# Tail of the last batch: final adjacency product by column halves, with the matching residual sum and layer-norm statistics

A Trainium2 kernel in raw Bass, reviewed for correctness before it was run.

## The reference

~~~python
import numpy as np
import jax
import jax.numpy as jnp
def _softmax(x, axis=-1):
    return jax.nn.softmax(x, axis=axis)
def _gelu(x):
    return jax.nn.gelu(x, approximate=True)
def _silu(x):
    return jax.nn.silu(x)
def _sigmoid(x):
    return jax.nn.sigmoid(x)
def _layernorm(x, axis=-1, eps=1e-05):
    m = jnp.mean(x, axis=axis, keepdims=True)
    v = jnp.var(x, axis=axis, keepdims=True)
    return (x - m) / jnp.sqrt(v + eps)
def _scatter_add(tgt, idx, src, axis=0):
    return tgt.at[idx].add(src)
def _segment_sum(src, seg, n):
    return jax.ops.segment_sum(src, seg, n)
kernel_name = 'mk_adj_resnorm_d2_adj_r2_34768e'
def setup_inputs(seed: int=0):
    np.random.seed(seed)
    _w = jnp.asarray
    def _rec_inputs():
        import jax
        import jax.numpy as jnp
        _gk = jax.random.key(seed)
        x = -0.0003929 + 0.9999 * jax.random.normal(jax.random.fold_in(_gk, 1), (16, 512, 256), jnp.float32)
        _w = (1.0 + jnp.arange(512, dtype=jnp.float32)) ** (-0.5)
        _w = _w / _w.mean()
        _pij = jnp.clip(0.00390625 * _w[:, None] * _w[None, :], 0.0, 1.0)
        _a = jax.random.uniform(jax.random.fold_in(_gk, 2), (16, 512, 512)) < _pij
        _a = jnp.logical_or(_a, jnp.eye(512, dtype=bool))
        _af = _a.astype(jnp.float32)
        _af = _af * jax.random.uniform(jax.random.fold_in(_gk, 3), (16, 512, 512), jnp.float32, 0.05, 1)
        adj = _af
        return (x, adj)
    x, adj = _rec_inputs()
    def _L0_gnn_setup():
        import jax, jax.numpy as jnp
        import numpy as np
        B, N, C_IN, C_OUT = (8, 2048, 256, 256)
        key = jax.random.key(seed)
        k1, k2, k3, k4 = jax.random.split(key, 4)
        node_features = jax.random.normal(k1, (B, N, C_IN), dtype=jnp.float32)
        adj_matrix = jax.random.uniform(k2, (B, N, N), dtype=jnp.float32)
        W = jax.random.normal(k3, (C_IN, C_OUT), dtype=jnp.float32) / np.sqrt(C_IN)
        b = jax.random.normal(k4, (C_OUT,), dtype=jnp.float32) * 0.01
        return {'node_features': node_features, 'adj_matrix': adj_matrix, 'W': W, 'b': b}
    _L0_gnn_all = _L0_gnn_setup()
    _L0_gnn_in = {k: v for k, v in _L0_gnn_all.items() if k in ('W', 'b')}
    del _L0_gnn_all
    def _L1_gnn_setup():
        import jax, jax.numpy as jnp
        import numpy as np
        B, N, F_IN, F_HID, F_OUT = (32, 512, 256, 256, 256)
        def _gcn_layer(x, adj, W, b):
            support = jnp.einsum('bnf,fh->bnh', x, W)
            return jnp.einsum('bnm,bmh->bnh', adj, support) + b
        key = jax.random.key(seed)
        ks = jax.random.split(key, 8)
        def xavier(k, fan_in, fan_out):
            bound = float(np.sqrt(6.0 / (fan_in + fan_out)))
            return jax.random.uniform(k, (fan_in, fan_out), jnp.float32, -bound, bound)
        return {'batch_graph': jax.random.normal(ks[0], (B, N, F_IN), jnp.float32), 'adj': jax.random.uniform(ks[1], (B, N, N), jnp.float32), 'W1': xavier(ks[2], F_IN, F_HID), 'b1': jnp.zeros((F_HID,), jnp.float32), 'W2': xavier(ks[3], F_HID, F_HID), 'b2': jnp.zeros((F_HID,), jnp.float32), 'W3': xavier(ks[4], F_HID, F_OUT), 'b3': jnp.zeros((F_OUT,), jnp.float32)}
    _L1_gnn_all = _L1_gnn_setup()
    _L1_gnn_in = {k: v for k, v in _L1_gnn_all.items() if k in ('W1', 'b1', 'W2', 'b2', 'W3', 'b3')}
    del _L1_gnn_all
    return {'x': x, 'adj': adj, 'L0_gnn_W': _L0_gnn_in['W'], 'L0_gnn_b': _L0_gnn_in['b'], 'L1_gnn_W1': _L1_gnn_in['W1'], 'L1_gnn_b1': _L1_gnn_in['b1'], 'L1_gnn_W2': _L1_gnn_in['W2'], 'L1_gnn_b2': _L1_gnn_in['b2'], 'L1_gnn_W3': _L1_gnn_in['W3'], 'L1_gnn_b3': _L1_gnn_in['b3']}
def reference(x, adj, L0_gnn_W, L0_gnn_b, L1_gnn_W1, L1_gnn_b1, L1_gnn_W2, L1_gnn_b2, L1_gnn_W3, L1_gnn_b3):
    import jax
    import jax.numpy as jnp
    def _L0_gnn_ref(node_features, adj_matrix, W, b):
        import jax, jax.numpy as jnp
        import numpy as np
        B, N, C_IN, C_OUT = (8, 2048, 256, 256)
        num_neighbours = adj_matrix.sum(axis=-1, keepdims=True)
        h = jnp.einsum('bni,io->bno', node_features, W) + b
        h = jnp.einsum('bnm,bmo->bno', adj_matrix, h)
        return h / num_neighbours
    def _L1_gnn_ref(batch_graph, adj, W1, b1, W2, b2, W3, b3):
        import jax, jax.numpy as jnp
        import numpy as np
        B, N, F_IN, F_HID, F_OUT = (32, 512, 256, 256, 256)
        def _gcn_layer(x, adj, W, b):
            support = jnp.einsum('bnf,fh->bnh', x, W)
            return jnp.einsum('bnm,bmh->bnh', adj, support) + b
        x = jax.nn.relu(_gcn_layer(batch_graph, adj, W1, b1))
        x = jax.nn.relu(_gcn_layer(x, adj, W2, b2))
        out = _gcn_layer(x, adj, W3, b3)
        return out
    x = _layernorm(x + _L0_gnn_ref(x, adj, L0_gnn_W, L0_gnn_b), axis=-1)
    x = _layernorm(x + _L1_gnn_ref(x, adj, L1_gnn_W1, L1_gnn_b1, L1_gnn_W2, L1_gnn_b2, L1_gnn_W3, L1_gnn_b3), axis=-1)
    return x
_drawn_inputs = setup_inputs
def setup_inputs(seed=0):
    import zlib
    import numpy as np
    out = dict(_drawn_inputs(seed))
    spreads = {'L1_gnn_b1': (0.0, 0.1), 'L1_gnn_b2': (0.0, 0.1), 'L1_gnn_b3': (0.0, 0.1)}
    factors = {'L0_gnn_b': 4.781}
    for name, (base, spread) in spreads.items():
        noise = np.random.default_rng([zlib.crc32(name.encode()), seed]).standard_normal(out[name].shape)
        drawn = base * np.exp(spread * noise) if base else spread * noise
        out[name] = jnp.asarray(drawn.astype(out[name].dtype))
    for name, factor in factors.items():
        out[name] = (out[name] * factor).astype(out[name].dtype)
    return out
~~~

## The kernel before

This version passed the check below.

Parts that the change does not touch are left out, as marked.

~~~python
from contextlib import ExitStack
import concourse.bass as bass
from concourse import mybir
ALU = mybir.AluOpType
ACT = mybir.ActivationFunctionType
F32 = mybir.dt.float32
F32R = mybir.dt.float32r
P = 128
RING = 3
DMA = 16
EPS = 1e-5
ONES = 2
H_ROW = 320
WARM = 18
def build(nc, xT, x, adjT, adj, w0, w123, b03, b12, out):
    NB = x.shape[0]
    T = x.shape[2]
    F = x.shape[3]
    KF = F // P
    N = T * P
    TURNS = (NB - 1) // RING
    assert NB == TURNS * RING + 1
    with ExitStack() as ctx:
        def sb(name, shape, dt):
            return ctx.enter_context(nc.sbuf_tensor(name, shape, dt))
        def sem(name):
            return ctx.enter_context(nc.semaphore(name))
        xT_raw = sb("xT_raw", [P, T, F], F32)
        x_raw = sb("x_raw", [P, T, F], F32)
        adj_raw = sb("adj_raw", [P, T, N], F32)
        adj_rows = sb("adj_rows", [P, T, N], F32)
        w_raw = sb("w_raw", [P, 4, KF, F], F32)
        b03_all = sb("b03_all", [P, 2 * F], F32)
        b0_all, b3_all = b03_all[:, 0:F], b03_all[:, F:2 * F]
        b12_col = sb("b12_col", [P, 16], F32)
        b1_col, b2_col = b12_col[:, 0:KF], b12_col[:, KF:2 * KF]
        zeros = sb("zeros", [P, F], F32R)
        eps_col = sb("eps_col", [P, 1], F32)
        sqrt_eps = sb("sqrt_eps", [P, 1], F32)
        def pair(name, shape):
            return sb(name + "_hi", shape, F32R), sb(name + "_lo", shape, F32R)
        w_both = sb("w_both", [P, 4, KF, 2, F], F32R)
        w_hi, w_lo = w_both[:, :, :, 0, :], w_both[:, :, :, 1, :]
        adj_hi, adj_lo = pair("adj", [P, RING, T, N])
        x1_hi, x1_lo = pair("x1", [P, T, F])
        s2_hi, s2_lo = pair("s2", [P, T, F])
        inv_rows = sb("inv_rows", [P, T], F32)
        std1 = sb("std1", [P, T], F32)
        xT_hi, xT_lo = pair("xT", [P, T, F])
        g_hi, g_lo = pair("g", [P, KF, N])
        x2_hi, x2_lo = pair("x2", [P, KF, N])
        x3_hi, x3_lo = pair("x3", [P, KF, N])
        s3_hi, s3_lo = pair("s3", [P, T, F])
        h_hi, h_lo = pair("h", [P, T, H_ROW])
        h_half = sb("h_half", [P, F], F32)
        s3_half = sb("s3_half", [P, F], F32)
        xb = sb("xb", [P, T, F], F32)
        v1 = sb("v1", [P, T, F], F32)
        x1 = sb("x1", [P, T, F], F32)
        x1b = sb("x1b", [P, RING, T, F], F32)
        v2 = sb("v2", [P, T, F], F32)
        y = sb("y", [P, T, F], F32)
        rows = sb("rows", [P, T], F32)
        stats1 = sb("stats1", [P, T, 6], F32)
        stats2 = sb("stats2", [P, T, 6], F32)
        moments1 = sb("moments1", [P, T, 2], F32)
        moments2 = sb("moments2", [P, T, 2], F32)
        std2 = sb("std2", [P, T], F32)
        rstd1 = sb("rstd1", [P, T], F32)
        shift1 = sb("shift1", [P, T], F32)
        rstd2 = sb("rstd2", [P, T], F32)
        bank_b = [ctx.enter_context(nc.psum_tensor(f"bank_b{j}", [P, 512], F32)) for j in range(T)]
        bank_a = [ctx.enter_context(nc.psum_tensor(f"bank_a{j}", [P, 512], F32)) for j in range(T)]
        w0_loaded = sem("w0_loaded")
        w123_loaded = sem("w123_loaded")
        b03_loaded = sem("b03_loaded")
        b12_loaded = sem("b12_loaded")
        xT1_loaded = sem("xT1_loaded")
        xT_loaded = sem("xT_loaded")
        x_loaded = sem("x_loaded")
        adj_loaded = [sem(f"adj_half{n}_loaded") for n in range(2)]
        adj1_loaded = [sem(f"adj1_half{n}_loaded") for n in range(2)]
        adj_tile_split = [[sem(f"adj{i}_tile{k}_split") for k in range(T)] for i in range(2)]
        x1_tile_split = [sem(f"x1_tile{k}_split") for k in range(T)]
        shift1_ready = sem("shift1_ready")
        x1_loaded = sem("x1_loaded")
        rows_loaded = sem("rows_loaded")
        rows_ready = sem("rows_ready")
        inv_rows_ready = sem("inv_rows_ready")
        stored = sem("stored")
        eps_set = sem("eps_set")
        zeros_set = sem("zeros_set")
        ones_set = sem("ones_set")
        w_hi_ready = sem("w_hi_ready")
        w123_split = [sem(f"w{n}_split") for n in range(1, 4)]
        w0_hi_ready = sem("w0_hi_ready")
        w0_split = sem("w0_split")
        xT_hi_ready = sem("xT_hi_ready")
        xT_split = sem("xT_split")
        adj_hi_ready = sem("adj_hi_ready")
        adj_split = sem("adj_split")
        xb_ready = sem("xb_ready")
        p0_done = sem("p0_done")
        p1_done = sem("p1_done")
        p2_done = sem("p2_done")
        p3_done = sem("p3_done")
        p4_done = sem("p4_done")
        p5_done = sem("p5_done")
        p6_done = sem("p6_done")
        p7_done = sem("p7_done")
        h_joined = sem("h_joined")
        s3_joined = sem("s3_joined")
# ... lines 113 to 134 left out
        s3_hi_ready = sem("s3_hi_ready")
        s3_split = sem("s3_split")
        v2_ready = sem("v2_ready")
        stats2_ready = sem("stats2_ready")
        moments2_ready = sem("moments2_ready")
        std2_ready = sem("std2_ready")
        rstd2_ready = sem("rstd2_ready")
# ... lines 142 to 145 left out
        def out_of(batch):
            return v1 if batch is LAST else y
        def before(batch, n=1):
            return batch[0], batch[1] - n
        def slot(batch):
            return batch[1] % RING
        FIRST, LAST = (0, 0), (TURNS - 1, RING)
        second = before(FIRST, -1)
        def three_passes(pe, acc, st, mv, start, stop):
            pe.matmul(acc, st[0], mv[0], start=start, stop=False)
            pe.matmul(acc, st[0], mv[1], start=False, stop=False)
            return pe.matmul(acc, st[1], mv[0], start=False, stop=stop)
        adj1_raw = adj_rows
        xT1_raw, x1_raw = y, v2
        def bank_g(batch):
            return bank_b[0:2] if batch is FIRST else bank_a[2:4]
# ... lines 162 to 170 left out
        def _(sp):
            sp.sem_inc(stored, DMA)
            def half_of(half, n):
                return slice(half * n // 2, (half + 1) * n // 2)
            sp.sem_inc(rows_ready, 2 * T)
# ... lines 176 to 183 left out
            def load(i, adj_free, rows_free):
                for half in range(2):
                    tiles = half_of(half, T)
                    adj_free(half)
                    sp.dma_start(adj_raw[:, tiles, :], adjT[i, :, tiles, :]).then_inc(adj_loaded[half], DMA)
                sp.wait_ge(xT_split, i * 2)
                sp.dma_start(xT_raw[:, :, :], xT[i]).then_inc(xT_loaded, DMA)
# ... lines 191 to 193 left out
                sp.dma_start(adj_rows[:, :, :], adj[i]).then_inc(rows_loaded, DMA)
            def third_adj_free(half):
                for k in range(half * T // 2, (half + 1) * T // 2):
                    sp.wait_ge(adj_tile_split[0][k], 1)
# ... lines 198 to 203 left out
            with sp.Fori(3, NB) as i:
                load(i, lambda half: sp.wait_ge(adj_split, (i - 3) * T + (half + 1) * T // 2),
                     lambda: sp.wait_ge(rows_ready, i * T))
                sp.wait_ge(y_ready, (i - 1) * T)
# ... lines 208 to 215 left out
        def _(pe):
            def xw_product(done, bank, st, n, ready, side_by_side=False):
                for j in range(T):
                    ready(j)
                    for k in range(KF):
# ... lines 221 to 225 left out
                        else:
                            mm = three_passes(pe, bank[j][:, 0:F], (hi, lo), mv, k == 0, k == KF - 1)
                    mm.then_inc(done, 1)
            def columns(t):
                return lambda k, j: t[:, k, j * P:(j + 1) * P]
            def features(t):
                return lambda k, j: t[:, j, k * P:(k + 1) * P]
            def p0(nxt, reader, read, banks=bank_b):
                def ready(j):
                    if j % (T // 2) == 0:
# ... lines 236 to 244 left out
            def p0_first():
                for j in range(T):
                    half = j // (T // 2)
                    pe.wait_ge(xT_hi_ready, half + 1)
                    for k in range(KF):
                        pe.matmul(bank_b[j][:, 0:F], features(xT_hi)(k, j), w_hi[:, 0, k, :], start=k == 0, stop=False)
                    pe.wait_ge(w0_split, 1)
                    for k in range(KF):
                        pe.matmul(bank_b[j][:, 0:F], features(xT_hi)(k, j), w_lo[:, 0, k, :], start=False, stop=False)
                    pe.wait_ge(xT_split, half + 1)
                    for k in range(KF):
                        mm = pe.matmul(bank_b[j][:, 0:F], features(xT_lo)(k, j), w_hi[:, 0, k, :],
                                       start=False, stop=k == KF - 1)
                    mm.then_inc(p0_done, 1)
            def p1_first(tiles):
                for k in range(T):
                    pe.wait_ge(h_split, max(k + 1, len(tiles)))
                    pe.wait_ge(adj_tile_split[0][k], 1)
                    for j in tiles:
                        cols = slice(j * P, (j + 1) * P)
                        mm = three_passes(pe, bank_b[j][:, 0:F + ONES],
                                          (adj_hi[:, 0, k, cols], adj_lo[:, 0, k, cols]),
                                          (h_hi[:, k, 0:F + ONES], h_lo[:, k, 0:F + ONES]), k == 0, k == T - 1)
                        if k == T - 1:
                            mm.then_inc(p1_done, 1)
            def p2_first(tiles):
                for k in tiles:
                    pe.wait_ge(x1_tile_split[k], 1)
                    for f in range(KF):
                        cols = slice(f * P, (f + 1) * P)
                        mm = three_passes(pe, bank_g(FIRST)[f][:, :], (x1_hi[:, k, cols], x1_lo[:, k, cols]),
                                          (adj_hi[:, 0, k, :], adj_lo[:, 0, k, :]), k == 0, k == T - 1)
                        if k == T - 1:
                            mm.then_inc(p2_done, 1)
            def p1(new, tiles=range(T)):
                if new is not second:
                    pe.wait_ge(h_split, at(new, T, T))
                    pe.wait_ge(adj_split, at(new, T, -T))
                s = slot(new)
                width = F + ONES if new is second else F
                for j in tiles:
                    cols = slice(j * P, (j + 1) * P)
                    for k in range(T):
                        if new is second and j == 0:
                            pe.wait_ge(h_split, at(new, T, k + 1))
                            pe.wait_ge(adj_tile_split[1][k], 1)
                        mm = three_passes(pe, bank_v1(new)[j][:, 0:width],
                                          (adj_hi[:, s, k, cols], adj_lo[:, s, k, cols]),
                                          (h_hi[:, k, 0:width], h_lo[:, k, 0:width]), k == 0, k == T - 1)
                    mm.then_inc(p1_done, 1)
            def adj_product_T(batch, done, banks, st, split):
                s = slot(batch)
                for f in range(KF):
                    cols = slice(f * P, (f + 1) * P)
                    for k in range(T):
                        if f == 0:
                            pe.wait_ge(split, at(batch, T, k + 1))
                        mm = three_passes(pe, banks[f][:, :], (st[0][:, k, cols], st[1][:, k, cols]),
                                          (adj_hi[:, s, k, :], adj_lo[:, s, k, :]), k == 0, k == T - 1)
                    mm.then_inc(done, 1)
            def p2(new):
                adj_product_T(new, p2_done, bank_a[2:4], (x1_hi, x1_lo), x1_split)
            def p3(new):
                pe.wait_ge(g_split, at(new, KF, KF))
                for f in range(KF):
                    cols = slice(f * P, (f + 1) * P)
                    for side in (slice(0, N // 2), slice(N // 2, N)):
                        for k in range(KF):
                            mm = three_passes(pe, bank_x2(new)[f][:, side],
                                              (w_hi[:, 1, k, cols], w_lo[:, 1, k, cols]),
                                              (g_hi[:, k, side], g_lo[:, k, side]), k == 0, k == KF - 1)
                    mm.then_inc(p3_done, 1)
            def p4(old):
                pe.wait_ge(x2_split, at(old, KF, KF))
                xw_product(p4_done, bank_s2(old), (columns(x2_hi), columns(x2_lo)), 2, lambda j: None)
            def p5(old):
                adj_product_T(old, p5_done, bank_a[0:2], (s2_hi, s2_lo), s2_split)
            def p6(old, reader, read):
                def ready(j):
                    pe.wait_ge(reader, at(read, T, j + 1))
                pe.wait_ge(x3_split, at(old, KF, KF))
                xw_product(p6_done, bank_b, (columns(x3_hi), columns(x3_lo)), 3, ready, side_by_side=True)
            def p6_last(old):
                for k in range(KF):
                    pe.wait_ge(x3_split, at(LAST, KF, k + 1))
                    for j in range(T):
                        cols = slice(j * P, (j + 1) * P)
                        if k == 0 and j < T // 2:
                            pe.wait_ge(v2_ready, at(old, T, j + 1))
                        mm = three_passes(pe, bank_b[j][:, 0:F], (x3_hi[:, k, cols], x3_lo[:, k, cols]),
                                          (w_hi[:, 3, k, :], w_lo[:, 3, k, :]), k == 0, k == KF - 1)
                        if k == KF - 1:
                            mm.then_inc(p6_done, 1)
            def p7(old, tiles=range(T), banks=bank_b):
                if old is not LAST:
                    pe.wait_ge(s3_split, at(old, T, T))
                hi, lo = (s3_last_hi, s3_last_lo) if old is LAST else (s3_hi, s3_lo)
                s = slot(old)
                for j in tiles:
                    cols = slice(j * P, (j + 1) * P)
                    for k in range(T):
                        if old is LAST and j == 0:
                            pe.wait_ge(s3_split, at(old, T, k + 1))
                        mm = three_passes(pe, banks[j][:, 0:F],
                                          (adj_hi[:, s, k, cols], adj_lo[:, s, k, cols]),
                                          (hi[:, k, :], lo[:, k, :]), k == 0, k == T - 1)
                    mm.then_inc(p7_done, 1)
            def step(new):
                old, nxt = before(new), before(new, -1)
                p5(old)
                p2(new)
                p6(old, v1_ready, new)
                p3(new)
                p7(old)
                p0(nxt, v2_ready, old)
                p4(new)
                p1(nxt)
            warm_up()
            pe.wait_ge(w0_hi_ready, 1)
            p0_first()
            pe.wait_ge(ones_set, 2 * T)
            p1_first(range(0, T // 2))
            for j in range(T // 2, T):
                p1_first(range(j, j + 1))
            p0(second, None, None, bank_a)
            p2_first(range(0, T))
            p1(second, range(0, 1))
            pe.wait_ge(w123_split[0], 1)
            p3(FIRST)
            p1(second, range(1, 3))
            pe.wait_ge(w123_split[1], 1)
            p4(FIRST)
            p1(second, range(3, T))
            pe.wait_ge(w123_split[2], 1)
            with pe.Fori(0, TURNS - 1) as turn:
                for r in range(1, RING + 1):
                    step((turn, r))
            for r in range(1, RING):
                step((TURNS - 1, r))
            old = before(LAST)
            p5(old)
            p2(LAST)
            p6(old, v1_ready, LAST)
            p3(LAST)
            p7(old, range(0, 2))
            p4(LAST)
            p5(LAST)
            p7(old, range(2, 3), bank_a)
            p6_last(old)
            p7(old, range(3, T), bank_a)
            p7(LAST)
        @block.scalar
        def _(act):
            def copy_hi(dst, src):
                return act.activation(dst, src, ACT.Copy)
            def split_w(n):
                act.wait_ge(w123_loaded, DMA)
                copy_hi(w_hi[:, n, :, :], w_raw[:, n, :, :]).then_inc(w_hi_ready, 1)
            def split_xT(nxt, half):
                tiles = slice(half * T // 2, (half + 1) * T // 2)
                if nxt is second:
                    act.wait_ge(xT1_loaded, DMA)
                elif nxt is FIRST:
                    act.wait_ge(xT_loaded, DMA)
                else:
                    act.wait_ge(xT_loaded, at(nxt, DMA, 0))
                if nxt is not FIRST:
                    act.wait_ge(p0_done, at(nxt, T, 0))
                raw = xT1_raw if nxt is second else xT_raw
                copy_hi(xT_hi[:, tiles, :], raw[:, tiles, :]).then_inc(xT_hi_ready, 1)
            def split_adj(nxt, k):
                if k % (T // 2) == 0:
                    if nxt is FIRST:
                        act.wait_ge(adj_loaded[k // (T // 2)], DMA)
                    elif nxt is second:
                        act.wait_ge(adj1_loaded[k // (T // 2)], DMA)
                    else:
                        act.wait_ge(adj_loaded[k // (T // 2)], at(nxt, DMA, 0))
                raw = adj1_raw if nxt is second else adj_raw
                copy_hi(adj_hi[:, slot(nxt), k, :], raw[:, k, :]).then_inc(adj_hi_ready, 1)
            def row_sum(nxt, j):
                if j == 0:
                    act.wait_ge(rows_loaded, at(nxt, DMA, -DMA))
                act.activation(adj_rows[:, j, :], adj_rows[:, j, :], ACT.Copy,
                               accum_out=rows[:, j:j + 1]).then_inc(rows_ready, 1)
            def h(new, banks=bank_b, tiles=range(T)):
                for j in tiles:
                    if j == 0 and new is not FIRST and new is not second:
                        act.wait_ge(p0_done, at(new, T, 1))
                        act.activation(h_half[:, :], banks[0][:, F:2 * F], ACT.Copy).then_inc(h_second_half, 1)
                        act.wait_ge(h_joined, at(new, 1, -1))
                    else:
                        act.wait_ge(p0_done, at(new, T, j + 1))
                    copy_hi(h_hi[:, j, 0:F], banks[j][:, 0:F]).then_inc(h_hi_ready, 1)
            def s2(old, tiles=range(T)):
                for j in tiles:
                    act.wait_ge(p4_done, at(old, T, j + 1))
                    copy_hi(s2_hi[:, j, :], bank_s2(old)[j][:, 0:F]).then_inc(s2_hi_ready, 1)
            def s3(old):
                hi = s3_last_hi if old is LAST else s3_hi
                for j in range(T):
                    if j == 0 and old is not LAST:
                        act.wait_ge(p6_done, at(old, T, 1))
                        act.activation(s3_half[:, :], bank_b[0][:, F:2 * F], ACT.Copy).then_inc(s3_second_half, 1)
                        act.wait_ge(s3_joined, at(old, 1, 1))
                    else:
                        act.wait_ge(p6_done, at(old, T, j + 1))
                    copy_hi(hi[:, j, :], bank_b[j][:, 0:F]).then_inc(s3_hi_ready, 1)
            def std_1(new, j):
                act.wait_ge(moments1_ready, at(new, T, j + 1))
# ... lines 455 to 473 left out
            def g(new, f):
                act.wait_ge(p2_done, at(new, KF, f + 1))
                copy_hi(g_hi[:, f, :], bank_g(new)[f][:, :]).then_inc(g_hi_ready, 1)
            def relu_split(done, batch, f, bank, bias, hi, ready):
                act.wait_ge(done, at(batch, KF, f + 1))
                act.activation(hi[:, f, :], bank[:, :], ACT.Relu, bias=bias[:, f:f + 1])
# ... lines 480 to 489 left out
            def norm2(old, tiles=range(T), nxt=None):
                for j in tiles:
                    act.wait_ge(moments2_ready, at(old, T, j + 1))
                    act.activation(std2[:, j:j + 1], moments2[:, j, 1:2], ACT.Sqrt,
                                   bias=eps_col[:, :]).then_inc(std2_ready, 1)
# ... lines 495 to 574 left out
        def _(dve):
            def sub_hi(lo, full, hi):
                return dve.tensor_tensor(lo, full, hi.bitcast(F32), ALU.subtract)
            def split_xT(nxt, half):
                tiles = slice(half * T // 2, (half + 1) * T // 2)
                dve.wait_ge(xT_hi_ready, at(nxt, 2, half + 1))
                sub_hi(xT_lo[:, tiles, :], xT_raw[:, tiles, :], xT_hi[:, tiles, :]).then_inc(xT_split, 1)
            def split_adj_tile(i, k):
                dve.wait_ge(adj_hi_ready, i * T + k + 1)
                raw = adj1_raw if i else adj_raw
                sub_hi(adj_lo[:, i, k, :], raw[:, k, :], adj_hi[:, i, k, :]).then_inc(adj_tile_split[i][k], 1)
            def split_x1_tile(j):
                dve.wait_ge(x1_hi_ready, j + 1)
                dve.wait_ge(x1_ready, j + 1)
                sub_hi(x1_lo[:, j, :], x1[:, j, :], x1_hi[:, j, :]).then_inc(x1_tile_split[j], 1)
            def split_w(n):
                dve.wait_ge(w_hi_ready, n)
                sub_hi(w_lo[:, n, :, :], w_raw[:, n, :, :], w_hi[:, n, :, :]).then_inc(w123_split[n - 1], 1)
            def join(bank, half):
                return dve.tensor_tensor(bank[:, 0:F], bank[:, 0:F], half[:, :], ALU.add)
            def h(new, banks=bank_b, tiles=range(T)):
                if new is not FIRST and new is not second:
                    dve.wait_ge(h_second_half, at(new, 1, -1))
                    join(banks[0], h_half).then_inc(h_joined, 1)
                for j in tiles:
                    dve.wait_ge(h_hi_ready, at(new, T, j + 1))
                    sub_hi(h_lo[:, j, 0:F], banks[j][:, 0:F], h_hi[:, j, 0:F]).then_inc(h_split, 1)
            def s2(old, tiles=range(T)):
                for j in tiles:
                    dve.wait_ge(s2_hi_ready, at(old, T, j + 1))
                    sub_hi(s2_lo[:, j, :], bank_s2(old)[j][:, 0:F], s2_hi[:, j, :]).then_inc(s2_split, 1)
            def s3(old):
                hi, lo = (s3_last_hi, s3_last_lo) if old is LAST else (s3_hi, s3_lo)
                if old is not LAST:
                    dve.wait_ge(s3_second_half, at(old, 1, 1))
                    join(bank_b[0], s3_half).then_inc(s3_joined, 1)
                for j in range(T):
                    dve.wait_ge(s3_hi_ready, at(old, T, j + 1))
                    sub_hi(lo[:, j, :], bank_b[j][:, 0:F], hi[:, j, :]).then_inc(s3_split, 1)
            def norm1_early(new, turns=range(T + 2)):
                for j in turns:
                    a, b, c = j, j - 1, j - 2
                    if a < T:
# ... lines 618 to 621 left out
                        dve.scalar_tensor_tensor(v1[:, a, :], bank_v1(new)[a][:, 0:F], inv_rows[:, a:a + 1], xb[:, a, :],
                                                 ALU.mult, ALU.add).then_inc(v1_ready, 1)
                    if 0 <= b < T:
                        dve.wait_ge(std1_ready, at(new, T, b + 1))
                        dve.reciprocal(rstd1[:, b:b + 1], std1[:, b:b + 1]).then_inc(rstd1_ready, 1)
                        dve.wait_ge(rstd1_ready, at(new, T, b + 1))
                        if new is FIRST:
                            dve.tensor_scalar(shift1[:, b:b + 1], moments1[:, b, 0:1], rstd1[:, b:b + 1], -1.0,
                                              ALU.mult, ALU.mult).then_inc(shift1_ready, 1)
                        else:
                            dve.wait_ge(x1b_ready, at(new, T, b + 1 - T))
                            dve.tensor_scalar(x1[:, b, :], v1[:, b, :], moments1[:, b, 0:1], rstd1[:, b:b + 1],
                                              ALU.subtract, ALU.mult).then_inc(x1_ready, 1)
                    if a < T:
                        dve.wait_ge(v1_ready, at(new, T, a + 1))
                        dve.bn_stats(stats1[:, a, :], v1[:, a, :]).then_inc(stats1_ready, 1)
                    if 0 <= c < T and new is not FIRST:
                        dve.wait_ge(x1_hi_ready, at(new, T, c + 1))
                        sub_hi(x1_lo[:, c, :], x1[:, c, :], x1_hi[:, c, :]).then_inc(x1_split, 1)
                    if a < T:
                        dve.wait_ge(eps_set, 1)
                        dve.wait_ge(stats1_ready, at(new, T, a + 1))
                        dve.bn_aggr(moments1[:, a, :], stats1[:, a, :]).then_inc(moments1_ready, 1)
            def norm1(new):
                for j in range(T + 2):
# ... lines 647 to 655 left out
                    if a < T:
# ... lines 657 to 659 left out
                        dve.scalar_tensor_tensor(v1[:, a, :], bank_v1(new)[a][:, 0:F], inv_rows[:, a:a + 1], xb[:, a, :],
                                                 ALU.mult, ALU.add).then_inc(v1_ready, 1)
                    if 0 <= b < T:
                        dve.wait_ge(x1b_ready, at(new, T, b + 1 - T))
# ... lines 664 to 666 left out
                    if a < T:
                        dve.wait_ge(v1_ready, at(new, T, a + 1))
                        dve.bn_stats(stats1[:, a, :], v1[:, a, :]).then_inc(stats1_ready, 1)
                    if 0 <= c < T:
                        dve.wait_ge(x1_hi_ready, at(new, T, c + 1))
                        sub_hi(x1_lo[:, c, :], x1[:, c, :], x1_hi[:, c, :]).then_inc(x1_split, 1)
                    if a < T:
                        dve.wait_ge(eps_set, 1)
                        dve.wait_ge(stats1_ready, at(new, T, a + 1))
                        dve.bn_aggr(moments1[:, a, :], stats1[:, a, :]).then_inc(moments1_ready, 1)
            def g(new, f):
                dve.wait_ge(g_hi_ready, at(new, KF, f + 1))
                sub_hi(g_lo[:, f, :], bank_g(new)[f][:, :], g_hi[:, f, :]).then_inc(g_split, 1)
            def x2(new, f):
                dve.wait_ge(x2_hi_ready, at(new, KF, f + 1))
                sub_hi(x2_lo[:, f, :], bank_x2(new)[f][:, :], x2_hi[:, f, :]).then_inc(x2_split, 1)
            def x3(old, f):
                dve.wait_ge(x3_hi_ready, at(old, KF, f + 1))
                sub_hi(x3_lo[:, f, :], bank_a[f][:, :], x3_hi[:, f, :]).then_inc(x3_split, 1)
            def sum_v2(old, a, banks=bank_b):
                if a == 0:
                    dve.wait_ge(x1b_ready, at(old, T, T))
                dve.wait_ge(p7_done, at(old, T, a + 1))
                dve.tensor_tensor(v2[:, a, :], banks[a][:, 0:F], x1b[:, slot(old), a, :],
                                  ALU.add).then_inc(v2_ready, 1)
            def stats_2(old, a):
                dve.wait_ge(v2_ready, at(old, T, a + 1))
                dve.bn_stats(stats2[:, a, :], v2[:, a, :]).then_inc(stats2_ready, 1)
            def moments_2(old, a):
                dve.wait_ge(eps_set, 1)
                dve.wait_ge(stats2_ready, at(old, T, a + 1))
                dve.bn_aggr(moments2[:, a, :], stats2[:, a, :]).then_inc(moments2_ready, 1)
            def rstd_2(old, b):
                dve.wait_ge(std2_ready, at(old, T, b + 1))
                dve.reciprocal(rstd2[:, b:b + 1], std2[:, b:b + 1]).then_inc(rstd2_ready, 1)
            def y_out(old, b):
                if b == 0 and old is not LAST:
                    dve.wait_ge(stored, at(old, DMA, DMA))
                dve.wait_ge(rstd2_ready, at(old, T, b + 1))
                dve.tensor_scalar(out_of(old)[:, b, :], v2[:, b, :], moments2[:, b, 0:1], rstd2[:, b:b + 1],
                                  ALU.subtract, ALU.mult).then_inc(y_ready, 1)
            def norm2(old, turns=range(T + 1), banks=bank_b):
                for j in turns:
                    a, b = j, j - 1
                    if a < T:
                        sum_v2(old, a, banks)
                    if b >= 0:
                        rstd_2(old, b)
                    if a < T:
                        stats_2(old, a)
                    if b >= 0:
                        y_out(old, b)
                    if a < T:
                        moments_2(old, a)
            def norm2_last():
                norm2(LAST, range(0, T - 1))
                sum_v2(LAST, T - 1)
                stats_2(LAST, T - 1)
                moments_2(LAST, T - 1)
                for b in (T - 2, T - 1):
                    rstd_2(LAST, b)
                    y_out(LAST, b)
            def step(new, last=False):
                old, nxt = before(new), before(new, -1)
                x3(old, 0)
                x3(old, 1)
                g(new, 0)
                g(new, 1)
                s3(old)
                x2(new, 0)
                x2(new, 1)
                if not last:
                    norm2(old)
                    h(nxt)
                    s2(new)
                    norm1(nxt)
            dve.memset(zeros[:, :].bitcast(F32), 0.0).then_inc(zeros_set, 1)
            dve.memset(eps_col[:, :], EPS).then_inc(eps_set, 1)
            for j in range(T):
                dve.memset(h_hi[:, j, F:F + ONES].bitcast(F32), 1.0).then_inc(ones_set, 1)
                dve.memset(h_lo[:, j, F:F + ONES].bitcast(F32), 0.0).then_inc(ones_set, 1)
            dve.wait_ge(w0_loaded, DMA)
            dve.tensor_copy(w_hi[:, 0, :, :], w_raw[:, 0, :, :]).then_inc(w0_hi_ready, 1)
            dve.wait_ge(w0_hi_ready, 1)
            sub_hi(w_lo[:, 0, :, :], w_raw[:, 0, :, :], w_hi[:, 0, :, :]).then_inc(w0_split, 1)
            split_xT(FIRST, 0)
            split_xT(FIRST, 1)
            split_adj_tile(0, 0)
            h(FIRST, tiles=range(0, 2))
            split_adj_tile(0, 2)
            h(FIRST, tiles=range(2, T))
            norm1_early(FIRST, range(0, T))
            split_x1_tile(1)
            split_adj_tile(1, 0)
            norm1_early(FIRST, range(T, T + 1))
            split_x1_tile(2)
            dve.sem_inc(x1_split, T)
            split_adj_tile(1, 1)
            split_adj_tile(1, 2)
            h(second, bank_a)
            g(FIRST, 0)
            g(FIRST, 1)
            norm1_early(second, range(0, 1))
            split_w(3)
            x2(FIRST, 0)
            x2(FIRST, 1)
            norm1_early(second, range(1, 2))
# ... lines 774 to 791 left out
        def _(pool):
            def add_b0(batch, tiles=range(T)):
                if batch is FIRST:
                    pool.wait_ge(x_loaded, DMA)
                elif batch is second:
                    pool.wait_ge(x1_loaded, DMA)
                else:
                    pool.wait_ge(x_loaded, at(batch, DMA, 0))
                raw = x1_raw if batch is second else x_raw
                for j in tiles:
                    if batch is not FIRST:
                        pool.wait_ge(v1_ready, at(batch, T, j + 1 - T))
                    pool.tensor_tensor(xb[:, j, :], raw[:, j, :], b0_all[:, :], ALU.add).then_inc(xb_ready, 1)
            def add_b3(batch, tiles=range(T)):
                for j in tiles:
                    pool.wait_ge(x1_ready, at(batch, T, j + 1))
                    pool.tensor_tensor(x1b[:, slot(batch), j, :], x1[:, j, :], b3_all[:, :],
                                       ALU.add).then_inc(x1b_ready, 1)
            def split_w(n):
                pool.wait_ge(w_hi_ready, n)
                pool.tensor_tensor(w_lo[:, n, :, :], w_raw[:, n, :, :], w_hi[:, n, :, :].bitcast(F32),
                                   ALU.subtract).then_inc(w123_split[n - 1], 1)
            def split_adj_tile(i, k):
                pool.wait_ge(adj_hi_ready, i * T + k + 1)
                raw = adj1_raw if i else adj_raw
                pool.tensor_tensor(adj_lo[:, i, k, :], raw[:, k, :], adj_hi[:, i, k, :].bitcast(F32),
                                   ALU.subtract).then_inc(adj_tile_split[i][k], 1)
            def split_x1_tile(j):
# ... lines 820 to 823 left out
            def split_xT1():
                pool.wait_ge(xT_split, 2)
                for half in range(2):
                    tiles = slice(half * T // 2, (half + 1) * T // 2)
                    pool.wait_ge(xT_hi_ready, 2 + half + 1)
                    pool.tensor_tensor(xT_lo[:, tiles, :], xT1_raw[:, tiles, :], xT_hi[:, tiles, :].bitcast(F32),
                                       ALU.subtract).then_inc(xT_split, 1)
# ... lines 831 to 836 left out
            def split_xT(nxt):
                for half in range(2):
                    tiles = slice(half * T // 2, (half + 1) * T // 2)
                    pool.wait_ge(xT_hi_ready, at(nxt, 2, half + 1))
                    pool.tensor_tensor(xT_lo[:, tiles, :], xT_raw[:, tiles, :], xT_hi[:, tiles, :].bitcast(F32),
                                       ALU.subtract).then_inc(xT_split, 1)
# ... lines 843 to 873 left out
def kernel(**inputs):
# ... lines 875 to 879 left out
    NB, N, F = x.shape
    T, KF = N // P, F // P
# ... lines 882 to 891 left out
    arrays["b03"] = np.tile(np.concatenate([np.asarray(inputs["L0_gnn_b"]), np.asarray(inputs["L1_gnn_b3"])]), (P, 1))
# ... lines 893 to 896 left out
    args = [nc.dram_tensor(k, a.shape, mybir.dt.from_np(a.dtype), kind="ExternalInput").ap()
            for k, a in arrays.items()]
    y = nc.dram_tensor("out_y", (NB, P, T, F), F32, kind="ExternalOutput").ap()
# ... lines 900 to 903 left out
~~~

## The change

The change shortens the serial tail after the last matmul of the last batch. The final row tile of `p7(LAST)` is computed as two column halves, each with its own accumulation group and its own `p7_done` increment. VectorE can then add the residual and take `bn_stats` on the first half while TensorE works on the second. The two sets of statistics are combined by one `bn_aggr` from the new `stats2_last`, and the normalisation of tile T-2 is fitted into the gaps.

~~~diff
--- before.py
+++ after.py
@@ -62,8 +62,9 @@
         y = sb("y", [P, T, F], F32)
         rows = sb("rows", [P, T], F32)
         stats1 = sb("stats1", [P, T, 6], F32)
         stats2 = sb("stats2", [P, T, 6], F32)
+        stats2_last = sb("stats2_last", [P, 2, 6], F32)
         moments1 = sb("moments1", [P, T, 2], F32)
         moments2 = sb("moments2", [P, T, 2], F32)
         std2 = sb("std2", [P, T], F32)
         rstd1 = sb("rstd1", [P, T], F32)
@@ -335,21 +336,21 @@
                                           (w_hi[:, 3, k, :], w_lo[:, 3, k, :]), k == 0, k == KF - 1)
                         if k == KF - 1:
                             mm.then_inc(p6_done, 1)
             def p7(old, tiles=range(T), banks=bank_b):
-                if old is not LAST:
-                    pe.wait_ge(s3_split, at(old, T, T))
+                pe.wait_ge(s3_split, at(old, T, T))
                 hi, lo = (s3_last_hi, s3_last_lo) if old is LAST else (s3_hi, s3_lo)
                 s = slot(old)
                 for j in tiles:
                     cols = slice(j * P, (j + 1) * P)
-                    for k in range(T):
-                        if old is LAST and j == 0:
-                            pe.wait_ge(s3_split, at(old, T, k + 1))
-                        mm = three_passes(pe, banks[j][:, 0:F],
-                                          (adj_hi[:, s, k, cols], adj_lo[:, s, k, cols]),
-                                          (hi[:, k, :], lo[:, k, :]), k == 0, k == T - 1)
-                    mm.then_inc(p7_done, 1)
+                    parts = 2 if old is LAST and j == T - 1 else 1
+                    for part in range(parts):
+                        side = slice(part * F // parts, (part + 1) * F // parts)
+                        for k in range(T):
+                            mm = three_passes(pe, banks[j][:, side],
+                                              (adj_hi[:, s, k, cols], adj_lo[:, s, k, cols]),
+                                              (hi[:, k, side], lo[:, k, side]), k == 0, k == T - 1)
+                        mm.then_inc(p7_done, 1)
             def step(new):
                 old, nxt = before(new), before(new, -1)
                 p5(old)
                 p2(new)
@@ -719,14 +720,22 @@
                     if a < T:
                         moments_2(old, a)
             def norm2_last():
                 norm2(LAST, range(0, T - 1))
-                sum_v2(LAST, T - 1)
-                stats_2(LAST, T - 1)
-                moments_2(LAST, T - 1)
-                for b in (T - 2, T - 1):
-                    rstd_2(LAST, b)
-                    y_out(LAST, b)
+                for half in range(2):
+                    cols = slice(half * F // 2, (half + 1) * F // 2)
+                    dve.wait_ge(p7_done, at(LAST, T, T) + half)
+                    dve.tensor_tensor(v2[:, T - 1, cols], bank_b[T - 1][:, cols], x1b[:, slot(LAST), T - 1, cols],
+                                      ALU.add).then_inc(v2_ready, 1)
+                    if half == 0:
+                        rstd_2(LAST, T - 2)
+                    dve.wait_ge(v2_ready, at(LAST, T, T) + half)
+                    dve.bn_stats(stats2_last[:, half, :], v2[:, T - 1, cols]).then_inc(stats2_ready, 1)
+                dve.wait_ge(stats2_ready, at(LAST, T, T) + 1)
+                dve.bn_aggr(moments2[:, T - 1, :], stats2_last[:, :, :]).then_inc(moments2_ready, 1)
+                y_out(LAST, T - 2)
+                rstd_2(LAST, T - 1)
+                y_out(LAST, T - 1)
             def step(new, last=False):
                 old, nxt = before(new), before(new, -1)
                 x3(old, 0)
                 x3(old, 1)
~~~

## The check

The check is the build for the chip, then a run in the instruction-level simulator with its race detector on. The run must end, and the outputs must be finite and agree with the reference within bounds. The ways it can end:

A. it passes
B. a data race: two accesses to the same memory (SBUF, PSUM or DRAM) that nothing orders, a PSUM bank conflict among them
C. a semaphore race: a wait that different increments can meet, or an increment or clear that is not ordered with a wait and can change what the wait sees
D. deadlock or hang: instructions wait on each other for ever, whether the build finds the cycle, the simulator stops, or the run times out
E. NaN or inf turns up in an output or on the way
F. wrong values: finite, but they differ from the reference by more than the check allows
G. a read of memory that was never written or still holds another tile's data, or an access out of bounds
H. the build refuses the kernel: no space, an operand or instruction that the hardware rules do not allow, or a check of the builder such as low-precision accumulation
I. the chip stops the program with an error

## The review, before the run

Sizes: T = 4, F = 256, KF = 2, RING = 3. The reference has 16 batches, so LAST is batch 15.

**Semaphore counts.** Taking `at(batch, T, n)` as batch·T + n, as its other uses imply, `at(LAST, T, T)` is 64.
- `p7_done` stands at 60 before LAST. Tiles 0 to 2 bring it to 63, and the halves of tile 3 bring it to 64 and 65. The waits `at(LAST, T, T) + half` ask for 64 and 65.
- `v2_ready` and `stats2_ready` follow the same 61 to 65 sequence, each incremented by VectorE alone. `bn_aggr` waits for `stats2_ready` at 65, so both halves are in.
- `moments2_ready`, `std2_ready`, `rstd2_ready` and `y_ready` still get one increment per tile, in the old order. The extra counts fall in the last batch, and no visible later wait is disturbed.

**Progress.** The moved `rstd_2(LAST, T - 2)` needs `std2_ready` at 63. ScalarE reaches that from `moments_2` of tile 2, issued in the last turn of `norm2(LAST, range(0, T - 1))`. The visible ScalarE `norm2` works per tile, so no cycle appears. `p7` now waits for all of `s3_split` before starting, which is stricter than before. `s3(LAST)` does not need `p7(LAST)`.

**SBUF hazards.** Each `bn_stats` waits for the `v2_ready` count of its own half. `y_out(LAST, T - 2)` waits for `rstd2_ready`, and its `moments2` value is covered through ScalarE's `std2_ready`. `x1b_ready` was awaited in full at tile 0. `stats2_last` is written in both rows before it is read. It adds 48 bytes per partition to a total near 204 kB, below the roughly 208 KiB usable.

**Shapes and numerics.** `side` is 0:128 and then 128:256 in both output and moving operand. The `adj` stationary slices are unchanged. Two equal groups of 128 combined by `bn_aggr` give the mean and variance of 256. The `[P, 2, 6]` input is the natural multi-group form.

**PSUM written-bits.** The second half's `start=True` clears the bits of the whole bank. The first group has already stopped, and its data stays. `p3` already runs two sequential groups in one bank, so sums are not lost.

**PSUM bank ownership: the least trusted place.** `p7(LAST)` uses the default `banks=bank_b`, so both halves go to `banks[j][:, side]` with j = 3. Each `bank_b` tensor is `[P, 512]` F32, exactly one 2 KiB bank. Both halves therefore share a bank and all four partition quadrants.

After half 0, `mm.then_inc(p7_done, 1)` raises the count to 64. TensorE goes straight into the 12 matmuls of half 1, with no wait before them. At 64, VectorE passes `dve.wait_ge(p7_done, at(LAST, T, T) + half)` and issues the `tensor_tensor` that reads `bank_b[T - 1][:, cols]`.

Nothing orders that read against the half-1 matmuls. They can overlap in time too: the increment that releases the read comes while 12 matmuls remain on TensorE.

The columns are disjoint, but that does not make it legal. The Trainium skill's "PSUM — Partial Sum Buffer" page says a TensorE write and a VectorE access to one bank and quadrant collide even at disjoint columns. It adds that the hardware raises an error rather than arbitrating, and tells authors to guard by bank.

The rest of the visible kernel keeps this rule. `p3` writes two sides of a bank but increments `p3_done` only after both. The old tail incremented `p7_done` once after the whole tile, so VectorE touched `bank_b[3]` only when TensorE had finished.

The second sum is safe because it waits for 65. Only the half-0 read is exposed. Sending half 1 to a free bank, or reading only after 65, would close it. A detector working purely by byte ranges would miss this, which is the main route to a pass.

Chances: A 16%, B 76%, C 1%, D 2%, E 0.5%, F 1%, G 1%, H 1.5%, I 1%.
Forecast: B

## The result

The version failed with a data race.

~~~text
PsumBankConflict: PSUM bank conflict (core 0): DVE READ(bank_b3) and the earlier PE WRITE(bank_b3) both use PSUM bank 3, partitions 0-31, and nothing orders them: the earlier instruction is PE instruction #3841 and engine DVE is only synchronized with PE instructions through #3829. Two engines may not access one 2048-byte PSUM bank within the same 32-partition quadrant at the same time, reads included and whether or not their bytes overlap (here partitions 0-127 on PE and 0-127 on DVE): the bank is one single-ported RAM per partition and the hardware does not arbitrate. On trn2 the NEFF runs to completion and NRT reports TRAINIUM_NC_ERROR_TYPE_PSUM_COLLISION (NRT_EXEC_COMPLETED_WITH_ERR, code 1004), a colliding read can return corrupted data and a colliding Activation or DVE write is mostly dropped; measured for every pairing of a PE write, an Activation read or write and a DVE read or write in one block, clean across quadrants and across banks. Order the two with a semaphore wait, or put them on different banks. (neuron-cc's scheduler fences such pairs, in a pass concourse does not run; Tile serializes the accesses to each PSUM bank.)
Prior Instruction I-2108 :  PE Matmult out=[dt.float32@bank_b3_set+128:[[512, 128], [1, 128]]] in=[dt.float32r@h_hi_set+1088:[[1280, 128], [1, 128]], dt.float32r@adj_lo_set+1920:[[6144, 128], [1, 128]]] start_tensor_calc=False stop_tensor_calc=True tile_size=(128, 128) tile_position=(0, 0)  update:S[p7_done]++1
Current Instruction I-3948 : DVE TensorTensor wait:S[p7_done]>=64 out=[dt.float32@v2_set+768:[[1024, 128], [1, 128]]] in=[dt.float32@bank_b3_set:[[512, 128], [1, 128]], dt.float32@x1b_set+768:[[3072, 128], [1, 128]]] op=AluOpType.add  update:S[v2_ready]++1
~~~

## The repair

A later version passed the same check. Against the failing version:

~~~diff
--- before.py
+++ after.py
@@ -146,18 +146,19 @@
             return turn * (RING * per) + (r * per + n)
         def out_of(batch):
             return v1 if batch is LAST else y
         def before(batch, n=1):
             return batch[0], batch[1] - n
         def slot(batch):
             return batch[1] % RING
         FIRST, LAST = (0, 0), (TURNS - 1, RING)
         second = before(FIRST, -1)
+        last_banks = (bank_b[T - 1], bank_a[0])
         def three_passes(pe, acc, st, mv, start, stop):
             pe.matmul(acc, st[0], mv[0], start=start, stop=False)
             pe.matmul(acc, st[0], mv[1], start=False, stop=False)
             return pe.matmul(acc, st[1], mv[0], start=False, stop=stop)
         adj1_raw = adj_rows
         xT1_raw, x1_raw = y, v2
         def bank_g(batch):
             return bank_b[0:2] if batch is FIRST else bank_a[2:4]
         def bank_x2(batch):
@@ -340,19 +341,19 @@
                 pe.wait_ge(s3_split, at(old, T, T))
                 hi, lo = (s3_last_hi, s3_last_lo) if old is LAST else (s3_hi, s3_lo)
                 s = slot(old)
                 for j in tiles:
                     cols = slice(j * P, (j + 1) * P)
                     parts = 2 if old is LAST and j == T - 1 else 1
                     for part in range(parts):
                         side = slice(part * F // parts, (part + 1) * F // parts)
                         for k in range(T):
-                            mm = three_passes(pe, banks[j][:, side],
+                            mm = three_passes(pe, (last_banks[part] if parts == 2 else banks[j])[:, side],
                                               (adj_hi[:, s, k, cols], adj_lo[:, s, k, cols]),
                                               (hi[:, k, side], lo[:, k, side]), k == 0, k == T - 1)
                         mm.then_inc(p7_done, 1)
             def step(new):
                 old, nxt = before(new), before(new, -1)
                 p5(old)
                 p2(new)
                 p6(old, v1_ready, new)
                 p3(new)
@@ -718,19 +719,19 @@
                     if b >= 0:
                         y_out(old, b)
                     if a < T:
                         moments_2(old, a)
             def norm2_last():
                 norm2(LAST, range(0, T - 1))
                 for half in range(2):
                     cols = slice(half * F // 2, (half + 1) * F // 2)
                     dve.wait_ge(p7_done, at(LAST, T, T) + half)
-                    dve.tensor_tensor(v2[:, T - 1, cols], bank_b[T - 1][:, cols], x1b[:, slot(LAST), T - 1, cols],
+                    dve.tensor_tensor(v2[:, T - 1, cols], last_banks[half][:, cols], x1b[:, slot(LAST), T - 1, cols],
                                       ALU.add).then_inc(v2_ready, 1)
                     if half == 0:
                         rstd_2(LAST, T - 2)
                     dve.wait_ge(v2_ready, at(LAST, T, T) + half)
                     dve.bn_stats(stats2_last[:, half, :], v2[:, T - 1, cols]).then_inc(stats2_ready, 1)
                 dve.wait_ge(stats2_ready, at(LAST, T, T) + 1)
                 dve.bn_aggr(moments2[:, T - 1, :], stats2_last[:, :, :]).then_inc(moments2_ready, 1)
                 y_out(LAST, T - 2)
                 rstd_2(LAST, T - 1)
~~~

## Which parts matter

Each of these was run through the same check:

- only the part of the repair at lines 155 to 155 (from `def three_passes(pe, acc, st, mv, start, stop):`) of the failing version: failed with a data race, as before
- the repair without its part at lines 349 to 349 (from `mm = three_passes(pe, banks[j][:, side],`) of the failing version: failed with a data race, as before
- the repair without its part at lines 727 to 727 (from `dve.tensor_tensor(v2[:, T - 1, cols], bank_b[T - 1][:, cols], x1b[:, s`) of the failing version: gave wrong values ("output 0 (16, 512, 256): relative error 3.291e-02 (under 2e-2 is asked for); farthest at (15, 47, 244): -0.017676452174782753 for 2.3958778381347656")

## Why

**The fault.** In the last batch, `parts = 2 if old is LAST and j == T - 1 else 1` splits row tile 3 into two accumulation groups of 128 columns. Both groups write through `three_passes(pe, banks[j][:, side],`. `p7(LAST)` takes the default `banks=bank_b`, so both land in `bank_b[3]`. That tensor is `[P, 512]` F32, which is exactly one 2 KiB bank.

**Order of events.** After half 0, `mm.then_inc(p7_done, 1)` raises the count to 64. TensorE then issues the 12 matmuls of half 1 (4 values of `k`, three passes each) with no wait before them.

VectorE stands at `dve.wait_ge(p7_done, at(LAST, T, T) + half)`, which is 64 for half 0. It passes and reads `bank_b[T - 1][:, cols]`. Nothing holds TensorE back until that read ends, and nothing holds the read back until half 1 ends.

**The tool's numbers agree.**
- VectorE is synchronized with PE through #3829 and the conflicting write is #3841. The gap of 12 is exactly the 12 matmuls of half 1.
- The write goes to `bank_b3_set+128`, the first column of half 1. Its operand offsets fit `k` = 3: 3·320 + 128 = 1088 into `h_hi`, and 3·512 + 384 = 1920 into `adj_lo` at slot 0, tile 3. With `stop_tensor_calc=True` it is the final matmul of half 1.
- The reader is the `TensorTensor` with `wait:S[p7_done]>=64`, starting at column 0 of `bank_b3`.

The bytes are disjoint. The conflict is over the bank, on all four partition quadrants.

**The repair.** `last_banks = (bank_b[T - 1], bank_a[0])` keeps half 0 in its old bank and sends half 1 to another one. The early read therefore touches a bank that TensorE has finished with. The read of half 1 waits for 65, which is raised by the last matmul into `bank_a[0]`. This is a cure and not a silencing, because the simultaneous use of one bank is gone while the overlap of the two engines stays.

`bank_a[0]` is free by then. `p5(LAST)` writes it, and VectorE's `x3` reads it and increments `x3_split`. `p6_last` waits for that count before TensorE reaches `p7(LAST)`.

**What the part runs decide.**
- The definition alone changes nothing: the race stays.
- Without the TensorE line, both halves still go to `bank_b[3]` and the race stays.
- Without the VectorE line, the race is gone but the values are wrong, with a relative error of 3.291e-02. VectorE then takes columns 128 to 255 from `bank_b[3]`, where no half-1 result was written. By the code those columns still hold what `p6_last` left there. The worst point, in batch 15 at feature 244, lies in that half.

So the TensorE line removes the race, and the VectorE line makes the reader follow the data. Both need the definition.

The split statistics in `stats2_last`, the single `bn_aggr`, the moved `rstd_2` and `y_out` calls and the simpler `s3_split` wait are unchanged in the passing version. None of them had to change to remove the fault.

**Not settled.** Making the half-0 read wait for 65 should also order the two engines, at the cost of the overlap (not run). The mapping of node 47 to a row tile depends on layout lines that are left out.

## On a chip

Yes, it can do harm: the Trainium skill's "PSUM — Partial Sum Buffer" page reports, as measured on trn2, that a matmul write and a VectorE read in one bank and quadrant at the same time raise a collision error, even on disjoint columns, and that colliding reads mostly return wrong data. The tool message also states the conflict whether or not the bytes overlap, gives status 1004 at the end of the run, and says that a colliding read can return corrupted data. This kernel itself was not run on a chip.

## The review in hindsight

The review was right, in both the letter and the place. The deciding step was to ask what TensorE does after the increment it had just counted: "TensorE goes straight into the 12 matmuls of half 1, with no wait before them." It paired that with the size of `bank_b`, `[P, 512]` F32, to show that the two column halves share a bank. It then refused to take disjoint columns as safety.

The tool's gap between #3829 and #3841 is the same 12. The review's first suggested cure, "Sending half 1 to a free bank", is the repair that passed. Its second, reading only after 65, was not run.

It also closed the nearby suspicion that the second `start=True` spoils the first half, by noting that only bits are cleared and that `p3` already runs two groups in one bank. The passing version keeps the two separate `start=True` groups, though now in different banks.

## What to carry to other kernels

When a matmul tile is split so that another engine can start on the first part early, give each part its own PSUM bank, after checking that the earlier accesses to that bank by other engines have been waited for, or hold the reader until the last write to the shared bank has completed and check that the next write to it waits for the reader. Disjoint columns of one bank do not keep two engines from colliding; accesses to different banks or different 32-partition quadrants ran clean where this was measured on trn2. At each increment that releases a reader, look at what the writer issues next and whether that goes to the same bank. When a part moves to another bank, move its reader as well, since changing only the writer trades the race for wrong values.
